# Bounding the number of indirect DMAs in flight on the gpsimd queue (page scatter and combine gather)

A Trainium2 kernel in raw Bass, reviewed for correctness before it was run.

## The reference

~~~python
import numpy as np
import jax
import jax.numpy as jnp
def _softmax(x, axis=-1):
    return jax.nn.softmax(x, axis=axis)
def _gelu(x):
    return jax.nn.gelu(x, approximate=True)
def _silu(x):
    return jax.nn.silu(x)
def _sigmoid(x):
    return jax.nn.sigmoid(x)
def _layernorm(x, axis=-1, eps=1e-05):
    m = jnp.mean(x, axis=axis, keepdims=True)
    v = jnp.var(x, axis=axis, keepdims=True)
    return (x - m) / jnp.sqrt(v + eps)
def _scatter_add(tgt, idx, src, axis=0):
    return tgt.at[idx].add(src)
def _segment_sum(src, seg, n):
    return jax.ops.segment_sum(src, seg, n)
kernel_name = 'mk_adaln_d1_jaxref_r8_268de6'
def setup_inputs(seed: int=0):
    np.random.seed(seed)
    _w = jnp.asarray
    def _L0_attn_setup():
        import jax, jax.numpy as jnp
        import numpy as np
        B, L, D = (4, 512, 128)
        DS, EXP, DC = (16, 2, 4)
        DI = EXP * D
        K_SYM = max(3, 2 * DC + 1)
        def _linear(x, w, b):
            return jnp.einsum('blc,oc->blo', x, w) + b
        def _dwconv(x, kernel, bias, pad_l, pad_r):
            y = jax.lax.conv_general_dilated(x.transpose(0, 2, 1), kernel, window_strides=(1,), padding=[(pad_l, pad_r)], dimension_numbers=('NCH', 'OIH', 'NCH'), feature_group_count=x.shape[-1])
            return y.transpose(0, 2, 1) + bias
        def _rmsnorm(x, w, eps=1e-06):
            scale = jax.lax.rsqrt(jnp.mean(x * x, axis=-1, keepdims=True) + eps)
            return w * x * scale
        key = jax.random.key(seed)
        ks = jax.random.split(key, 12)
        def n(k, shape, s=0.02):
            return jax.random.normal(k, shape, jnp.float32) * s
        return {'x': jax.random.normal(ks[0], (B, L, D), jnp.float32), 'norm_w': jnp.ones((D,), jnp.float32), 'in_w': n(ks[1], (2 * DI, D)), 'in_b': jnp.zeros((2 * DI,), jnp.float32), 'dwa_k': n(ks[2], (DI, 1, DC)), 'dwa_b': jnp.zeros((DI,), jnp.float32), 'A': n(ks[3], (DI, DS)), 'Bm': n(ks[4], (DS, DI)), 'sym_k': n(ks[5], (DI, 1, K_SYM)), 'sym_b': jnp.zeros((DI,), jnp.float32), 'pw_w': n(ks[6], (DI, DI)), 'pw_b': jnp.zeros((DI,), jnp.float32), 'ha_w': n(ks[7], (DI // 2, DI)), 'ha_b': jnp.zeros((DI // 2,), jnp.float32), 'hb_w': n(ks[8], (DI // 2, DI)), 'hb_b': jnp.zeros((DI // 2,), jnp.float32), 'fuse_w': n(ks[9], (DI, DI)), 'fuse_b': jnp.zeros((DI,), jnp.float32), 'out_w': n(ks[10], (D, DI)), 'out_b': jnp.zeros((D,), jnp.float32)}
    _L0_attn_in = _L0_attn_setup()
    def _L0_ffn_setup():
        import jax, jax.numpy as jnp
        import numpy as np
        NUM_EXPERTS = 160
        TOP_K = 8
        ROUTED_SCALE = 2.5
        HIDDEN = 128
        INTER = 64
        key = jax.random.key(seed)
        ks = jax.random.split(key, 7)
        B, S = (1, 256)
        return {'hidden_states': jax.random.normal(ks[0], (B, S, HIDDEN), dtype=jnp.float32), 'router_w': jax.random.normal(ks[1], (NUM_EXPERTS, HIDDEN), dtype=jnp.float32) * 0.02, 'expert_bias': jnp.zeros((NUM_EXPERTS,), dtype=jnp.float32), 'w_gate': jax.random.normal(ks[2], (NUM_EXPERTS, INTER, HIDDEN), dtype=jnp.float32) * 0.02, 'w_down': jax.random.normal(ks[3], (NUM_EXPERTS, HIDDEN, INTER), dtype=jnp.float32) * 0.02, 'w_gate_shared': jax.random.normal(ks[4], (INTER, HIDDEN), dtype=jnp.float32) * 0.02, 'w_down_shared': jax.random.normal(ks[5], (HIDDEN, INTER), dtype=jnp.float32) * 0.02}
    _L0_ffn_in = _L0_ffn_setup()
    _L0_c = _w((lambda *s: np.random.randn(*s).astype(np.float32) * 0.05)(4, 128))
    _L0_wmod = _w((lambda *s: np.random.randn(*s).astype(np.float32) * 0.05)(128, 6 * 128) * 128 ** (-0.5))
    _d = {'L0_attn_x': _L0_attn_in['x'], 'L0_attn_norm_w': _L0_attn_in['norm_w'], 'L0_attn_in_w': _L0_attn_in['in_w'], 'L0_attn_in_b': _L0_attn_in['in_b'], 'L0_attn_dwa_k': _L0_attn_in['dwa_k'], 'L0_attn_dwa_b': _L0_attn_in['dwa_b'], 'L0_attn_A': _L0_attn_in['A'], 'L0_attn_Bm': _L0_attn_in['Bm'], 'L0_attn_sym_k': _L0_attn_in['sym_k'], 'L0_attn_sym_b': _L0_attn_in['sym_b'], 'L0_attn_pw_w': _L0_attn_in['pw_w'], 'L0_attn_pw_b': _L0_attn_in['pw_b'], 'L0_attn_ha_w': _L0_attn_in['ha_w'], 'L0_attn_ha_b': _L0_attn_in['ha_b'], 'L0_attn_hb_w': _L0_attn_in['hb_w'], 'L0_attn_hb_b': _L0_attn_in['hb_b'], 'L0_attn_fuse_w': _L0_attn_in['fuse_w'], 'L0_attn_fuse_b': _L0_attn_in['fuse_b'], 'L0_attn_out_w': _L0_attn_in['out_w'], 'L0_attn_out_b': _L0_attn_in['out_b'], 'L0_ffn_router_w': _L0_ffn_in['router_w'], 'L0_ffn_expert_bias': _L0_ffn_in['expert_bias'], 'L0_ffn_w_gate': _L0_ffn_in['w_gate'], 'L0_ffn_w_down': _L0_ffn_in['w_down'], 'L0_ffn_w_gate_shared': _L0_ffn_in['w_gate_shared'], 'L0_ffn_w_down_shared': _L0_ffn_in['w_down_shared'], 'L0_c': _L0_c, 'L0_wmod': _L0_wmod}
    _x0 = _d['L0_attn_x']
    _d['L0_attn_x'] = jax.random.normal(jax.random.fold_in(jax.random.key(seed), 1), (4, 512, 128), dtype=_x0.dtype)
    del _x0
    return _d
def reference(L0_attn_x, L0_attn_norm_w, L0_attn_in_w, L0_attn_in_b, L0_attn_dwa_k, L0_attn_dwa_b, L0_attn_A, L0_attn_Bm, L0_attn_sym_k, L0_attn_sym_b, L0_attn_pw_w, L0_attn_pw_b, L0_attn_ha_w, L0_attn_ha_b, L0_attn_hb_w, L0_attn_hb_b, L0_attn_fuse_w, L0_attn_fuse_b, L0_attn_out_w, L0_attn_out_b, L0_ffn_router_w, L0_ffn_expert_bias, L0_ffn_w_gate, L0_ffn_w_down, L0_ffn_w_gate_shared, L0_ffn_w_down_shared, L0_c, L0_wmod):
    def _L0_attn_ref(x, norm_w, in_w, in_b, dwa_k, dwa_b, A, Bm, sym_k, sym_b, pw_w, pw_b, ha_w, ha_b, hb_w, hb_b, fuse_w, fuse_b, out_w, out_b):
        import jax, jax.numpy as jnp
        import numpy as np
        B, L, D = (4, 512, 128)
        DS, EXP, DC = (16, 2, 4)
        DI = EXP * D
        K_SYM = max(3, 2 * DC + 1)
        def _linear(x, w, b):
            return jnp.einsum('blc,oc->blo', x, w) + b
        def _dwconv(x, kernel, bias, pad_l, pad_r):
            y = jax.lax.conv_general_dilated(x.transpose(0, 2, 1), kernel, window_strides=(1,), padding=[(pad_l, pad_r)], dimension_numbers=('NCH', 'OIH', 'NCH'), feature_group_count=x.shape[-1])
            return y.transpose(0, 2, 1) + bias
        def _rmsnorm(x, w, eps=1e-06):
            scale = jax.lax.rsqrt(jnp.mean(x * x, axis=-1, keepdims=True) + eps)
            return w * x * scale
        residual = x
        h = _rmsnorm(x, norm_w)
        h = _linear(h, in_w, in_b)
        gate, val = (h[..., :DI], h[..., DI:])
        gate = jax.nn.sigmoid(gate)
        a = _dwconv(val, dwa_k, dwa_b, 1, 2)
        a = jnp.einsum('bld,ds->bls', a, A)
        a = jnp.einsum('bls,sd->bld', a, Bm)
        b = _dwconv(val, sym_k, sym_b, K_SYM // 2, K_SYM // 2)
        b = jax.nn.silu(b)
        b = _linear(b, pw_w, pw_b)
        a = _linear(a, ha_w, ha_b)
        b = _linear(b, hb_w, hb_b)
        y = jnp.concatenate([a, b], axis=-1)
        y = _linear(y, fuse_w, fuse_b)
        y = gate * y
        y = _linear(y, out_w, out_b)
        return residual + y
    def _L0_ffn_ref(hidden_states, router_w, expert_bias, w_gate, w_down, w_gate_shared, w_down_shared):
        import jax, jax.numpy as jnp
        import numpy as np
        NUM_EXPERTS = 160
        TOP_K = 8
        ROUTED_SCALE = 2.5
        HIDDEN = 128
        INTER = 64
        B, S, H = hidden_states.shape
        x = hidden_states.reshape(-1, H)
        T = x.shape[0]
        logits = x @ router_w.T + expert_bias[None, :]
        probs = jax.nn.sigmoid(logits)
        top_w, top_idx = jax.lax.top_k(probs, TOP_K)
        top_w = top_w / (jnp.sum(top_w, axis=-1, keepdims=True) + 1e-09)
        top_w = top_w * ROUTED_SCALE
        combine = jnp.zeros((T, NUM_EXPERTS), dtype=x.dtype)
        combine = combine.at[jnp.arange(T)[:, None], top_idx].set(top_w)
        h1 = jax.nn.silu(jnp.einsum('th,eih->eti', x, w_gate))
        h1w = h1 * combine.T[:, :, None]
        routed = jnp.einsum('eti,ehi->th', h1w, w_down)
        shared = jax.nn.silu(x @ w_gate_shared.T) @ w_down_shared.T
        return (routed + shared).reshape(B, S, H)
    x = L0_attn_x
    mod = (_silu(L0_c) @ L0_wmod).reshape(L0_c.shape[0], 6, 1, -1)
    sa, ca, ga, sb, cb, gb = (mod[:, 0], mod[:, 1], mod[:, 2], mod[:, 3], mod[:, 4], mod[:, 5])
    ga = (2 * (ga >= 0) - 1) * jnp.maximum(jnp.abs(ga), 0.25)
    gb = (2 * (gb >= 0) - 1) * jnp.maximum(jnp.abs(gb), 0.25)
    h = _layernorm(x, axis=-1) * (1 + ca) + sa
    x = x + ga * _L0_attn_ref(h, L0_attn_norm_w, L0_attn_in_w, L0_attn_in_b, L0_attn_dwa_k, L0_attn_dwa_b, L0_attn_A, L0_attn_Bm, L0_attn_sym_k, L0_attn_sym_b, L0_attn_pw_w, L0_attn_pw_b, L0_attn_ha_w, L0_attn_ha_b, L0_attn_hb_w, L0_attn_hb_b, L0_attn_fuse_w, L0_attn_fuse_b, L0_attn_out_w, L0_attn_out_b)
    h = _layernorm(x, axis=-1) * (1 + cb) + sb
    x = x + gb * _L0_ffn_ref(h, L0_ffn_router_w, L0_ffn_expert_bias, L0_ffn_w_gate, L0_ffn_w_down, L0_ffn_w_gate_shared, L0_ffn_w_down_shared)
    return x
_drawn_inputs = setup_inputs
def setup_inputs(seed=0):
    import zlib
    import numpy as np
    out = dict(_drawn_inputs(seed))
    spreads = {'L0_attn_norm_w': (1.0, 0.6),
     'L0_attn_in_b': (0.0, 0.8),
     'L0_attn_dwa_b': (0.0, 0.8),
     'L0_attn_sym_b': (0.0, 0.8),
     'L0_attn_pw_b': (0.0, 0.8),
     'L0_attn_ha_b': (0.0, 0.8),
     'L0_attn_hb_b': (0.0, 0.8),
     'L0_attn_fuse_b': (0.0, 0.8),
     'L0_attn_out_b': (0.0, 1.67),
     'L0_ffn_expert_bias': (0.0, 0.8)}
    factors = {'L0_attn_in_w': 8.0,
     'L0_attn_dwa_k': 8.0,
     'L0_attn_A': 8.0,
     'L0_attn_Bm': 8.0,
     'L0_attn_sym_k': 8.0,
     'L0_attn_pw_w': 8.0,
     'L0_attn_ha_w': 8.0,
     'L0_attn_hb_w': 8.0,
     'L0_attn_fuse_w': 8.0,
     'L0_attn_out_w': 8.0,
     'L0_ffn_router_w': 8.0,
     'L0_ffn_w_gate': 8.0,
     'L0_ffn_w_down': 8.0,
     'L0_ffn_w_gate_shared': 8.0,
     'L0_ffn_w_down_shared': 8.0}
    for name, (base, spread) in spreads.items():
        noise = np.random.default_rng([zlib.crc32(name.encode()), seed]).standard_normal(out[name].shape)
        drawn = base * np.exp(spread * noise) if base else spread * noise
        out[name] = jnp.asarray(drawn.astype(out[name].dtype))
    for name, factor in factors.items():
        out[name] = (out[name] * factor).astype(out[name].dtype)
    return out
~~~

## The kernel before

This version passed the check below.

Parts that the change does not touch are left out, as marked.

~~~python
from contextlib import ExitStack
import concourse.bass as bass
from concourse import mybir
F32 = mybir.dt.float32
F16 = mybir.dt.float16
I32 = mybir.dt.int32
U32 = mybir.dt.uint32
ALU = mybir.AluOpType
ACT = mybir.ActivationFunctionType
AX = mybir.AxisListType
P = 128
B, L, D = 4, 512, 128
DI = 2 * D
ML = DI // P
DS, DC = 16, 4
KS = 9
PADL = KS // 2
NT = L // P
E, TOPK, INTER = 160, 8, 64
ROUTED_SCALE = 2.5
PAIRS = E // 2
WS = 16.0
ES = 64.0
GROUPS = ((0,), (1, 2), (3,))
PARTS = len(GROUPS)
PART = [h for h, g in enumerate(GROUPS) for _ in g]
PLACE = [i for g in GROUPS for i, _ in enumerate(g)]
ENDS = [g[-1] for g in GROUPS]
T0 = 64
GP = 4
SLOTS = 2 * GP * T0
STATIC = PAIRS // GP
OPAGES = [len(g) * L * TOPK // T0 for g in GROUPS]
OVER = [n // (2 * GP) for n in OPAGES]
STEPS = [STATIC + n for n in OVER]
G0 = [sum(STEPS[:h]) for h in range(PARTS)]
O0 = [sum(OVER[:h]) for h in range(PARTS)]
XOV = E * T0
XROWS = [n * SLOTS for n in STEPS]
BIG = 32768.0
TBL = [sum(11 if len(g) > 1 else 7 for g in GROUPS[:h]) for h in range(PARTS + 1)]
XRING = 4
GRING = 2
WCOLS = 1024
PIECES = PAIRS * P // WCOLS
ZCOLS = 4096
ZEROS = [n * 2 * D // P // ZCOLS for n in XROWS]
SYMQ = 3
SPLIT = (6, 3)
NEWTON = 12
MAGIC = float(3 * 2 ** 22)
BITS = 1597463007.0
V = {}
_at = 0
for _n, _w in (("norm_w", 1), ("in_b", 4), ("dwa_b", ML), ("sym_b", ML), ("pw_b", ML),
               ("ha_b", 1), ("hb_b", 1), ("dwa_k", ML * DC), ("sym_k", ML * KS), ("A", ML * DS), ("BmT", ML * DS),
               ("cT", B), ("jcol", 1), ("phalf", 1), ("iota", E)):
    V[_n] = (_at, _w)
    _at += _w
NV = _at
M = {}
_at = 0
for _n, _w in (("in_wT", 2 * DI), ("inv", ML * D), ("haT", ML * P), ("hbT", ML * P),
               ("pw", ML * DI), ("fuseT", ML * DI)):
    M[_n] = (_at, _w)
    _at += _w
NM = _at
C = {}
_at = 0
for _n, _w in (("id", P), ("triu", P), ("ones", P), ("ones2", P), ("nthr", P), ("thr", E), ("isym", L), ("idwa", L)):
    C[_n] = (_at, _w)
    _at += _w
NCST = _at
def walk(setup, att, piece, table, step, comb):
    setup(0)
    att(0, "stat")
    setup(1)
    att(0, "norm")
    setup(2)
    att(0, "square")
    setup(3)
    att(0, "rms")
    setup(4)
    att(0, "low")
    att(0, "turn")
    setup(5)
    att(0, "conv0a")
    setup(6)
    att(0, "conv0b")
    att(0, "silu0")
    att(0, "wo")
    att(0, "conv1a")
    att(0, "conv1b")
    setup(7)
    att(0, "silu1")
    att(0, "gate")
    att(0, "orow")
    att(0, "base")
    att(1, "stat")
    piece(0, 4, 0, 0)
    att(1, "norm")
    piece(0, 0, 0, 1)
    att(0, "ya")
    setup(8)
    att(1, "square")
    att(1, "rms")
    att(1, "low")
    piece(4, 6, 1, 1)
    ahead = 0
    def early(n):
        nonlocal ahead
        for i in range(ahead, ahead + n):
            step(0, i)
        ahead += n
    for c in range(B):
        more = c + 1 < B
        now = ((0, 0, 0, 0), (0, 0, 0, 0), (2, 1, 1, 2), (3, 3, 2, 3))[c]
        front = more and c > 0
        if front:
            att(c + 1, "norm")
            att(c + 1, "square")
            att(c + 1, "base")
        att(c, "yb")
        if front:
            att(c + 1, "rms")
            att(c + 1, "low")
        elif more:
            att(c + 1, "base")
        att(c, "o")
        if c and c - 1 in ENDS:
            table(ENDS.index(c - 1), 1)
        if more:
            att(c + 1, "turn")
        if c == 1:
            piece(0, 0, 6, 7)
        early(now[0])
        att(c, "h2")
        if more:
            att(c + 1, "conv0a")
        early(now[1])
        if c == 0:
            setup(9)
        att(c, "sign")
        att(c, "turn2")
        att(c, "logit")
        if more:
            att(c + 1, "conv0b")
        if c:
            att(c - 1, "wk")
            if more:
                att(c + 1, "conv1a")
        else:
            setup(10)
        att(c, "mask")
        if c == 0:
            piece(6, 10, 1, 2)
            att(c + 1, "conv1a")
        if more:
            att(c + 1, "conv1b")
            att(c + 1, "silu0")
            att(c + 1, "silu1")
        early(now[2])
        if more:
            att(c + 1, "ya")
        att(c, "page")
        early(now[3])
        if more:
            att(c + 1, "gate")
            att(c + 1, "wo")
        att(c, "weigh")
        if more:
            att(c + 1, "orow")
        if c == 0:
            setup(11)
            piece(0, 0, 2, 6)
        elif c == 1:
            piece(0, 0, 7, 10)
        if c in ENDS:
            table(ENDS.index(c), 0)
    table(PARTS - 1, 1)
    att(B - 1, "wk")
    for i in range(ahead, STEPS[0] + 2):
        step(0, i)
    done = 0
    for h in range(1, PARTS):
        at = {1: {10: 1, 15: 2, 20: 3, 24: 4}, 2: {5: 5, 9: 6, 12: 7, 16: 8, 19: 9, 23: 10, 26: 11}}[h]
        for i in range(STEPS[h] + 2):
            step(h, i)
            while done < at.get(i, 0):
                comb(done)
                done += 1
    for n in range(done, B * NT):
        comb(n)
def build(nc, x, vecs, mats, wmod_d, outT_d, consts, rows, frow_d, symT, rsgT, sdT, idf_c, wg_d, wd_d, out):
    xs = [nc.dram_tensor(f"xs{h}", (XROWS[h], 2 * D), F16, kind="Internal").ap() for h in range(PARTS)]
    ys = [nc.dram_tensor(f"ys{h}", (XROWS[h], D), I32, kind="Internal").ap() for h in range(PARTS)]
    with ExitStack() as ctx:
        def sb(name, shape, dt=F32):
            return ctx.enter_context(nc.sbuf_tensor(name, shape, dt))
        def sem(name):
            return ctx.enter_context(nc.semaphore(name))
        bank = [ctx.enter_context(nc.psum_tensor(f"bank{i}", [P, 512], F32)) for i in range(8)]
        TB, A1, A2, A3, A4, XB, UB, YB = bank
        TBh, XBh = TB[:].bitcast(F16), XB[:].bitcast(F16)
        wg_h, wg_l = sb("wg_h", [P, PAIRS * P], F16), sb("wg_l", [P, PAIRS * P], F16)
        wd = sb("wd", [P, PAIRS * P])
        vec = sb("vec", [P, NV])
        cst = sb("cst", [P, NCST], F16)
        idf = sb("idf", [P, P])
        outT = sb("outT", [P, ML, D])
        rsg = sb("rsg", [P, E + INTER])
        rT, sgT = rsg[:, 0:E], rsg[:, E:E + INTER]
        sdf = sb("sdf", [INTER, P])
        win_h, win_l = sb("win_h", [P, DI], F16), sb("win_l", [P, DI], F16)
        wc_h, wc_l = sb("wc_h", [P, KS * DI], F16), sb("wc_l", [P, KS * DI], F16)
        wa_h, wa_l = sb("wa_h", [P, DC * DI], F16), sb("wa_l", [P, DC * DI], F16)
        wb = sb("wb", [P, ML, DI])
        wo = [sb(f"wo{i}", [P, ML, D]) for i in range(2)]
        brow = sb("brow", [P, E + D])
# ... lines 220 to 241 left out
        key = [sb(f"key{i}", [P, NT, E]) for i in range(2)]
        mx = sb("mx", [P, NT, TOPK])
        scb = key[0][:].rearrange("p n e -> p (n e)")[:, 0:B * P].rearrange("p (b r) -> p b r", b=B)
        junk = [t1[:].rearrange("p n d -> p (n d)")[:, E * i:E * (i + 1)] for i in range(3)]
        mask = sb("mask", [P, NT, E], F16)
        past = t1[:].rearrange("p n d -> p (n d)")[:, 0:2 * E].rearrange("p (n e) -> p n e", n=2)
        kx = [sb(f"kx{i}", [P, NT, TOPK]) for i in range(2)]
        wk = sb("wk", [P, NT, TOPK])
        idx = sb("idx", [P, B * NT, TOPK], U32)
        wt = sb("wt", [P, B * NT, TOPK])
        sm = [sb(f"sm{i}", [P, NT]) for i in range(2)]
        sme, rs = sb("sme", [P, NT]), sb("rs", [P, NT])
# ... lines 254 to 262 left out
        ones_e, held, fresh, jump = (sb(n, [P, E]) for n in ("ones_e", "held", "fresh", "jump"))
        otl = held
        tcol = sb("tcol", [P, 8])
        par_b = sb("par_b", [P, P])
        sel = [sb(f"sel{i}", [P, OPAGES[i]]) for i in range(PARTS)]
        tab = [sb(f"tab{i}", [1, OPAGES[i]], I32) for i in range(PARTS)]
        xg = [pool_a[:, 512 * i:512 * (i + 1)].bitcast(F16).rearrange("p (q d) -> p q d", q=GP) for i in range(XRING)]
        xT = [pool_a[:, 2048 + 512 * i:2560 + 512 * i].bitcast(F16).rearrange("p (a s) -> p a s", a=2)
              for i in range(2)]
        mat = pool_a
        pool_b = sb("pool_b", [P, 2048])
        ysb = [pool_b[:, 1024 * i:1024 * (i + 1)].rearrange("p (q d) -> p q d", d=D) for i in range(2)]
        wmod = pool_b[:, 0:6 * D]
        frow = pool_b[0:1, 6 * D:1024]
        gmag, gsgn = (pool_b[:, 1024 + i * DI:1024 + (i + 1) * DI].rearrange("p (k d) -> p k d", k=2) for i in range(2))
        pool_c = sb("pool_c", [P, 2048])
        yg = [pool_c[:, 1024 * i:1024 * (i + 1)].rearrange("p (k d) -> p k d", k=TOPK) for i in range(GRING)]
        zero = pool_c[:].bitcast(F16)
        dum = sb("dum", [P, 1])
        zo, ot = sb("zo", [P, D]), [sb(f"ot{i}", [P, D]) for i in range(2)]
        pool_d = sb("pool_d", [P, 2048])
        go = [pool_d[:, 512 * i:512 * (i + 1)] for i in range(2)]
        bd_all = pool_d[:, 1024:2048]
        bd = [bd_all[:, 512 * i:512 * (i + 1)].rearrange("p (q s) -> p q s", q=GP) for i in range(2)]
        gmat, qmat = pool_d[:, 0:P], pool_d[:, P:P + DI]
        waf = pool_d[:, 384:640]
        ak, a1, bm4 = (pool_d[:, 640 + i * DI:640 + (i + 1) * DI].rearrange("p (m k) -> p m k", m=ML) for i in range(3))
        bzc, byc, jbc = (pool_d[:, 1408 + 64 * i:1472 + 64 * i] for i in range(3))
        scol = pool_d[:, 1600:1728].rearrange("p (m k) -> p m k", m=ML)
        one64, jb = pool_d[0:1, 1728:1792], pool_d[:, 1792:1793]
        wzT = h2T[:].rearrange("p (q d) -> p q d", q=DC)
        def v(name, i=0, n=1):
            at = V[name][0] + i
            return vec[:, at:at + n]
        def m(name, i=0, n=None):
            at, w = M[name]
            return mat[:, at + i:at + (w if n is None else i + n)]
        def k(name, rows=P):
            at, w = C[name]
            return cst[0:rows, at:at + w]
        ebias, outb = brow[0:64, 0:E], brow[0:64, E:E + D]
        s = {n: sem(n) for n in (
            "ld_vec ld_wmod ld_mat ld_outT ld_cst ld_rows ld_frow ld_sym ld_rsg ld_sd ld_idf ld_wd w_hi w_lo pool_zero x_in0 x_in1 x_in2 x_in3 "
            "zeroed0 zeroed1 zeroed2 zset pads wz_zero one_set bd_zero scb_set mod_ps mod_half mod_set wo_set "
            "ak_set fold1 fold1_sb jb_set fold2 fold2_sb fold3 fold3_sb cols_set wk_ps rout_set wa_hi wa_lo rows_ps rows_hi rows_lo "
            "wb_ps wb_set sc_ps sc_hi sc_lo nws_set winf_set win_hi win_lo sym_set wc_hi wc_lo rr_set table_set "
            "stats aggr nb_set t1_set newton h_set hn_set sq_set u_set base_set sdg_set hr_hi hr_lo hnT_ps hnT_set conv_ps s_set gate_ps gate_set "
            "y_ps gy_set o_ps x2_set stats2 aggr2 nb2_set t2_set hm_set h2_set hl_hi hl_lo h2T_ps h2T_set lg_ps pr_set sh_ps ss_set "
            "mx_set rp_set mask_set rk_ps rank_read pg past_set kx_set idx_set wk_set sm_set rs_set "
            "wt_set sd_ps t3_set one_e init_set state "
            "tbl tbl_ps tbl_ps2 tab_set sel_set "
            "tr_ps xT_set up_ps g_set gm_set dn_ps y_set y1_set st_y0 st_y1 scat0 scat1 scat2 scat3 "
            "gath0 gath1 yw comb_read z_set ot_set out_st0 out_st1"
        ).split()}
        s |= {f"ld_wg{i}": sem(f"ld_wg{i}") for i in range(PIECES // 2)}
        ld_x = [sem(f"ld_x{i}") for i in range(XRING)]
        ov = out.rearrange("b (n p) d -> (b n) p d", p=P)
        def bc(ap, n):
            return ap.rearrange("p (t o) -> p t o", o=1).broadcast_to([P, ap.shape[1], n])
        def over(ap, n):
            return ap.rearrange("p (o e) -> p o e", o=1).broadcast_to([P, n, ap.shape[1]])
        def modr(c, j, n=NT):
            return mod[:, c:c + 1, j * D:(j + 1) * D].broadcast_to([P, n, D])
        def row(c, j):
            return mod[:, c, j * D:(j + 1) * D]
        def nth(c, what):
            return {"rstd": 2 if c else 0, "rms": 1 + 2 * c, "rstd2": 9 if c == B - 1 else 4 + 2 * c}[what]
        def landed(g, ring):
            return 16 * (g // ring + 1)
        def nothing(*_):
            return None
        def on_act(h_, n):
            return h_ == 0 and n < STATIC
        block = ctx.enter_context(nc.Block())
        @block.sync
        def _(sp):
            sp.dma_start(vec[:], vecs).then_inc(s["ld_vec"], 16)
            xv = x.rearrange("b (n p) d -> b p n d", p=P)
            def load_chunk(c):
                sp.dma_start(res[:, c * NT:(c + 1) * NT], xv[c]).then_inc(s[f"x_in{c}"], 16)
            load_chunk(0)
            sp.dma_start(wmod, wmod_d).then_inc(s["ld_wmod"], 16)
            sp.dma_start(mat[:, 0:NM], mats).then_inc(s["ld_mat"], 16)
            sp.dma_start(symr, symT.broadcast_to([P, KS * DI])).then_inc(s["ld_sym"], 16)
            sp.dma_start(idf[:], idf_c).then_inc(s["ld_idf"], 16)
            sp.dma_start(cst[:], consts).then_inc(s["ld_cst"], 16)
            sp.dma_start(outT[:], outT_d.rearrange("p (m d) -> p m d", m=ML)).then_inc(s["ld_outT"], 16)
            sp.dma_start(brow[:], rows.broadcast_to([P, E + D])).then_inc(s["ld_rows"], 16)
            sp.dma_start(frow, frow_d).then_inc(s["ld_frow"], 16)
            load_chunk(1)
            sp.dma_start(rsg[:], rsgT).then_inc(s["ld_rsg"], 16)
            sp.dma_start(sdf[:], sdT).then_inc(s["ld_sd"], 16)
            load_chunk(2)
            load_chunk(3)
            for i in range(PIECES):
                sp.dma_start(wd[:, i * WCOLS:(i + 1) * WCOLS], wg_d[:, i * WCOLS:(i + 1) * WCOLS]).then_inc(s[f"ld_wg{i // 2}"], 16)
            def clear(h_):
                of = xs[h_].rearrange("(p r) d -> p (r d)", p=P)
                for q in range(ZEROS[h_]):
                    sp.dma_start(of[:, q * ZCOLS:(q + 1) * ZCOLS], zero).then_inc(s[f"zeroed{h_}"], 16)
            sp.wait_ge(s["zset"], 1)
            clear(0)
            for i in range(PIECES):
                sp.wait_ge(s["w_lo"], i + 1)
                sp.dma_start(wd[:, i * WCOLS:(i + 1) * WCOLS], wd_d[:, i * WCOLS:(i + 1) * WCOLS]).then_inc(s["ld_wd"], 16)
                if i == 5:
                    clear(1)
            clear(2)
            def load(h_, i):
                g = G0[h_] + i
                r = g % XRING
                if g >= XRING:
                    sp.wait_ge(s["tr_ps"], g - XRING + 1)
                sp.dma_start(xg[r], xs[h_][i * SLOTS:(i + 1) * SLOTS].rearrange("(q p) d -> p q d", p=P))\
                    .then_inc(ld_x[r], 16)
            def store(h_, i):
                g = G0[h_] + i
                sp.wait_ge(s["y_set"], g + 1)
                if i >= STATIC:
                    sp.wait_ge(s["y1_set"], O0[h_] + i - STATIC + 1)
                p_ = P if i < STATIC else T0
                sp.dma_start(ys[h_][i * SLOTS:(i + 1) * SLOTS].rearrange("(q p) d -> p q d", p=p_),
                             ysb[g % 2][0:p_, 0:SLOTS // p_].bitcast(I32)).then_inc(s[f"st_y{g % 2}"], 16)
            def step(h_, i):
                if i == 0:
                    for c in GROUPS[h_]:
                        sp.wait_ge(s[f"scat{c}"], 16 * NT * TOPK)
                    if h_ == 0:
                        sp.wait_ge(s["wb_set"], 1)
                    for n in range(3):
                        load(h_, n)
                if i + 3 < STEPS[h_]:
                    load(h_, i + 3)
                if i >= 2:
                    store(h_, i - 2)
            def comb(n):
                sp.wait_ge(s["ot_set"], n + 1)
                sp.dma_start(ov[n], ot[n % 2][:]).then_inc(s[f"out_st{n % 2}"], 16)
            walk(nothing, nothing, nothing, nothing, step, comb)
            for i in range(2):
                sp.wait_ge(s[f"out_st{i}"], 16 * B * NT // 2)
        @block.gpsimd
        def _(pool):
            g = nc.gpsimd
            for i in range(2):
                g.memset(hnT[i][:, :, 0:PADL], 0.0).then_inc(s["pads"], 1)
                g.memset(hnT[i][:, :, PADL + L:], 0.0).then_inc(s["pads"], 1)
            def setup(n):
                if n == 0:
                    g.memset(ones_e[:], 1.0).then_inc(s["one_e"], 1)
                    pool.wait_ge(s["pool_zero"], 1)
                    for i in (4, 36):
                        g.memset(one64[:, i:i + 1], 1.0).then_inc(s["one_set"], 1)
                    pool.wait_ge(s["ld_vec"], 16)
                    for mm in range(ML):
                        for q in range(DC):
                            g.tensor_scalar(ak[:, mm, 32 * q:32 * q + DS], v("A", mm * DS, DS),
                                            v("dwa_k", mm * DC + q), None, ALU.mult)
                            g.tensor_copy(bm4[:, mm, 32 * q:32 * q + DS], v("BmT", mm * DS, DS))
                        for q in (0, 32):
                            g.tensor_scalar(scol[:, mm, q:q + KS], v("sym_k", mm * KS, KS), v("in_b", ML + mm), None,
                                            ALU.mult)
                            g.tensor_copy(scol[:, mm, q + KS:q + KS + 1], v("sym_b", mm))
                        last = g.tensor_copy(a1[:, mm, 32:32 + DS], v("A", mm * DS, DS))
                    last.then_inc(s["ak_set"], 1)
            def att(c, n):
                if n == "page":
                    h_ = PART[c]
                    if PLACE[c] == 0:
                        pool.wait_ge(s[f"zeroed{h_}"], 16 * ZEROS[h_])
                    pool.wait_ge(s["hl_lo"], c + 1)
                    for t in (2, 3, 0, 1):
                        if t % 2 == 0:
                            pool.wait_ge(s["idx_set"], 2 * c + 2 - t // 2)
                        for q in range(TOPK):
                            g.indirect_dma_start(xs[h_], bass.IndirectOffsetOnAxis(ap=idx[:, c * NT + t, q:q + 1], axis=0),
                                                 hl[c % 2][:, t, :], None).then_inc(s[f"scat{c}"], 16)
            def comb(n):
                h_ = PART[n // NT]
                if n % NT == 0 and PLACE[n // NT] == 0:
                    last = G0[h_] + STEPS[h_] - 1
                    for q in (last - 1, last):
                        pool.wait_ge(s[f"st_y{q % 2}"], landed(q, 2))
                if n == 0:
                    for i in range(PARTS):
                        pool.wait_ge(s[f"zeroed{i}"], 16 * ZEROS[i])
                if n >= GRING:
                    pool.wait_ge(s["comb_read"], n - GRING + 1)
                for q in range(TOPK):
                    g.indirect_dma_start(yg[n % GRING][:, q, :].bitcast(I32), None, ys[h_],
                                         bass.IndirectOffsetOnAxis(ap=idx[:, n, q:q + 1], axis=0))\
                        .then_inc(s[f"gath{n % GRING}"], 16)
            walk(setup, att, nothing, nothing, nothing, comb)
        @block.scalar
        def _(act):
            a = nc.scalar.activation
            def rows_of(b):
                act.wait_ge(s["mod_ps"], 2 * b + 1)
                a(mod[:, b, 0:512], XB[:], ACT.Copy).then_inc(s["mod_half"], 1)
                act.wait_ge(s["mod_ps"], 2 * b + 2)
                a(mod[:, b, 512:768], UB[:, 0:256], ACT.Copy).then_inc(s["mod_half"], 1)
            def taps_hi(q):
                w = slice(q * KS * DI // SYMQ, (q + 1) * KS * DI // SYMQ)
                act.wait_ge(s["sym_set"], q + 1)
                a(wc_h[:, w], symr[:, w], ACT.Copy).then_inc(s["wc_hi"], 1)
            def setup(n):
                if n == 0:
                    act.wait_ge(s["ld_vec"], 16)
                    a(scb, v("cT", 0, B).rearrange("p (b o) -> p b o", o=1).broadcast_to([P, B, P]), ACT.Silu)\
                        .then_inc(s["scb_set"], 1)
                    rows_of(0)
                elif n == 2:
                    rows_of(1)
                elif n == 4:
                    taps_hi(0)
                    taps_hi(1)
                elif n == 5:
                    taps_hi(2)
                    act.wait_ge(s["sc_ps"], 1)
                    a(rsym[0:32], A3[0:32, 0:DI], ACT.Copy, scale=ES)
                    a(tmp_h[32:64, 0], A3[32:64, 0:DI], ACT.Copy, scale=ES).then_inc(s["sc_hi"], 1)
                    act.wait_ge(s["winf_set"], 2)
                    a(win_h[:], winf[:, 0:DI], ACT.Copy).then_inc(s["win_hi"], 1)
                elif n == 7:
                    act.wait_ge(s["nws_set"], 2)
                    for i, bk in enumerate((XB, UB)):
                        act.wait_ge(s["wk_ps"], i + 1)
                        a(wa_h[:, 512 * i:512 * (i + 1)], bk[:], ACT.Identity, scale=nws[:, 0:1]).then_inc(s["wa_hi"], 1)
                    act.wait_ge(s["rows_ps"], 1)
                    a(rdwa[0:32], YB[0:32, 256:512], ACT.Copy, scale=WS)
                    a(tmp_h[32:64, 1], YB[32:64, 256:512], ACT.Copy, scale=WS).then_inc(s["rows_hi"], 1)
                    act.wait_ge(s["wb_ps"], 1)
                    a(wb[:].rearrange("p m o -> p (m o)"), TB[:], ACT.Copy, scale=WS).then_inc(s["wb_set"], 1)
                elif n == 8:
                    act.wait_ge(s["ld_rows"], 16)
                    a(rrtr[0:32], ebias[0:32], ACT.Copy, scale=ES)
                    a(tmp_h[32:64, 2, 0:E], ebias[32:64], ACT.Copy, scale=ES).then_inc(s["rr_set"], 1)
                elif n == 9:
                    rows_of(2)
                elif n == 10:
                    rows_of(3)
            def piece(i0, i1, *_):
                for i in range(i0, i1):
                    w = slice(i * WCOLS, (i + 1) * WCOLS)
                    act.wait_ge(s[f"ld_wg{i // 2}"], 32)
                    a(wg_h[:, w], wd[:, w], ACT.Copy, scale=ES).then_inc(s["w_hi"], 1)
            def att(c, n):
                if n == "norm":
                    act.wait_ge(s["nb_set"], 1 + (c > 0))
                    act.wait_ge(s["base_set"], c)
                    if c >= 2:
                        act.wait_ge(s["kx_set"], 2 * (c - 1))
                    for t in range(NT):
                        w = slice(c * NT + t, c * NT + t + 1)
                        last = a(t1[:, t, :], res[:, c * NT + t, :], ACT.Identity, bias=nb[:, w], scale=rstd[:, w])
                    last.then_inc(s["t1_set"], 1)
                elif n == "square":
                    act.wait_ge(s["hn_set"], c + 1)
                    for t in range(NT):
                        last = a(hr_h[:, t, :], h[:, t, :], ACT.Square, scale=D ** -0.5, accum_out=ms[:, t:t + 1])
                    last.then_inc(s["sq_set"], 1)
                elif n == "rms":
                    act.wait_ge(s["newton"], NEWTON * (nth(c, "rms") + 1))
                    for t in range(NT):
                        a(hr_h[:, t, :], h[:, t, :], ACT.Identity, scale=rms[:, t:t + 1]).then_inc(s["hr_hi"], 1)
                elif n == "orow":
                    act.wait_ge(s["rout_set"], 3 * c + 1)
                    a(rout[c % 2][0:32], obg[0:32], ACT.Copy, scale=ES)
                    a(ro_t[32:64], obg[32:64], ACT.Copy, scale=ES).then_inc(s["rout_set"], 1)
                elif n == "turn":
                    act.wait_ge(s["pads"], 4)
                    act.wait_ge(s["hnT_ps"], c + 1)
                    if c >= 2:
                        act.wait_ge(s["y_ps"], 2 * (c - 2) + 2)
                    a(hnT[c % 2][:, :, PADL:PADL + L], TBh.rearrange("p (a l) -> p a l", a=2), ACT.Copy)\
                        .then_inc(s["hnT_set"], 1)
                elif n in ("silu0", "silu1"):
                    q = int(n[4])
                    if c:
                        act.wait_ge(s["y_ps"], 2 * c)
                    act.wait_ge(s["conv_ps"], c * ML + q + 1)
                    a(s32[:, q, :], (A1, A2)[q][:], ACT.Silu, scale=1.0 / ES).then_inc(s["s_set"], 1)
                elif n == "gate":
                    if c:
                        act.wait_ge(s["o_ps"], c)
                    for q in range(ML):
                        act.wait_ge(s["gate_ps"], c * ML + q + 1)
                        a(gate[:, q, :], (A3, A4)[q][:], ACT.Tanh, bias=inb2[:, q:q + 1], scale=0.5 / ES)\
                            .then_inc(s["gate_set"], 1)
                elif n == "h2":
                    act.wait_ge(s["nb2_set"], c + 1)
                    act.wait_ge(s["base_set"], min(c + 2, B))
                    for t in range(NT):
                        a(t1[:, t, :], res[:, c * NT + t, :], ACT.Identity, bias=nb2[:, t:t + 1],
                          scale=rstd2[:, t:t + 1]).then_inc(s["t2_set"], 1)
                elif n == "sign":
                    a(dum[:], v("phalf"), ACT.Sigmoid).then_inc(s["table_set"], 1)
                elif n == "turn2":
                    if c >= 2:
                        act.wait_ge(s[f"scat{c - 2}"], 16 * NT * TOPK)
                    act.wait_ge(s["h2_set"], c * 2 + 2)
                    a(hl[c % 2][:, :, 0:D], h[:], ACT.Copy).then_inc(s["hl_hi"], 1)
                    act.wait_ge(s["h2T_ps"], c + 1)
                    a(h2T[:], TB[:], ACT.Copy).then_inc(s["h2T_set"], 1)
                elif n == "logit":
                    if c >= 2:
                        act.wait_ge(s["wk_set"], (c - 1) * NT * TOPK)
                    for q in range(2):
                        act.wait_ge(s["lg_ps"], 2 * c + q + 1)
                        a(pr[c % 2][:, 2 * q:2 * q + 2, :],
                          (A4, A3)[q][:, 0:2 * E].rearrange("p (n e) -> p n e", n=2),
                          ACT.Sigmoid).then_inc(s["pr_set"], 1)
                    act.wait_ge(s["sh_ps"], c + 1)
                    if c:
                        act.wait_ge(s["sd_ps"], c)
                    a(ss32[:], TB[0:INTER, :], ACT.Silu).then_inc(s["ss_set"], 1)
            def step(h_, i):
                if i < STEPS[h_]:
                    g = G0[h_] + i
                    act.wait_ge(s["tr_ps"], g + 1)
                    if g >= 2:
                        act.wait_ge(s["up_ps"], g - 1)
                    a(xT[g % 2].rearrange("p a s -> p (a s)"), XBh, ACT.Copy).then_inc(s["xT_set"], 1)
                if 1 <= i <= STEPS[h_]:
                    g = G0[h_] + i - 1
                    b = g % 2
                    act.wait_ge(s["up_ps"], g + 1)
                    if g >= 2:
                        act.wait_ge(s["dn_ps"], g - 1)
                    if g == 0:
                        act.wait_ge(s["bd_zero"], 1)
                    if i - 1 < STATIC:
                        u = UB[:].rearrange("p (q s) -> p q s", q=GP)
                        for half in range(2):
                            p_ = slice(64 * half, 64 * half + 64)
                            last = a(bd[b][p_, :, p_], u[p_, :, p_], ACT.Silu, scale=1.0 / ES)
                        last.then_inc(s["g_set"], 1)
                    else:
                        a(go[b], UB[:], ACT.Silu, scale=1.0 / ES).then_inc(s["g_set"], 1)
                if i >= 2 and on_act(h_, i - 2):
                    g = G0[h_] + i - 2
                    act.wait_ge(s["dn_ps"], g + 1)
                    if g >= 2:
                        act.wait_ge(s[f"st_y{g % 2}"], landed(g - 2, 2))
                    a(ysb[g % 2][:, 0:GP].rearrange("p q d -> p (q d)"), YB[:], ACT.Copy).then_inc(s["y_set"], 1)
                if i - 2 >= STATIC:
                    g = G0[h_] + i - 2
                    act.wait_ge(s["dn_ps"], g + 1)
                    act.wait_ge(s[f"st_y{g % 2}"], landed(g - 2, 2))
                    a(ysb[g % 2][0:T0, GP:2 * GP].rearrange("p q d -> p (q d)"), A1[0:T0], ACT.Copy).then_inc(s["y1_set"], 1)
            walk(setup, att, piece, nothing, step, nothing)
        @block.vector
        def _(dve):
            e = nc.vector
            def newton(dst, src, eps, n):
                at, w = NEWTON * n, src.shape[1]
                v_, q_, i_ = nv[:, 0:w], nq[:, 0:w], ni[:, 0:w]
                e.tensor_scalar(v_, src, eps, None, ALU.add).then_inc(s["newton"], 1)
                dve.wait_ge(s["newton"], at + 1)
                e.tensor_scalar(i_, v_.bitcast(I32), 1, None, ALU.logical_shift_right).then_inc(s["newton"], 1)
                dve.wait_ge(s["newton"], at + 2)
                e.tensor_scalar(dst.bitcast(I32), i_, -1.0, BITS, ALU.mult, ALU.add).then_inc(s["newton"], 1)
                for i in range(3):
                    dve.wait_ge(s["newton"], at + 3 + 3 * i)
                    e.tensor_tensor(q_, dst, dst, ALU.mult).then_inc(s["newton"], 1)
# ... lines 628 to 738 left out
            def att(c, n):
# ... lines 740 to 829 left out
                elif n == "wk":
# ... lines 831 to 833 left out
                    for t in range(NT):
                        for q in range(TOPK):
                            done = (c * NT + t) * TOPK + q
                            if t * TOPK + q >= 3:
                                dve.wait_ge(s["wk_set"], done - 2)
                            e.scalar_tensor_tensor(out=junk[(t * TOPK + q) % 3], in0=key[b][:, t, :],
                                                   scalar=kx[b][:, t, q:q + 1], in1=pr[b][:, t, :], op0=ALU.is_equal,
                                                   op1=ALU.mult, accum_out=wk[:, t, q:q + 1]).then_inc(s["wk_set"], 1)
# ... lines 842 to 845 left out
                    dve.wait_ge(s["rs_set"], 2 * c + 2)
                    dve.wait_ge(s["wk_set"], (c + 1) * NT * TOPK)
                    e.tensor_tensor(wt[:, tiles, :], wk[:], bc(rs[:], TOPK), ALU.mult).then_inc(s["wt_set"], 1)
                elif n == "mask":
                    b = c % 2
# ... lines 851 to 977 left out
            def comb(n):
                y = yg[n % GRING]
                at = 3 * n
                dve.wait_ge(s[f"gath{n % GRING}"], 16 * TOPK * (n // GRING + 1))
                dve.wait_ge(s["wt_set"], n // NT + 1)
                e.tensor_tensor(y, y, bc(wt[:, n, :], D), ALU.mult).then_inc(s["yw"], 1)
# ... lines 984 to 998 left out
        def _(pe):
# ... lines 1000 to 1075 left out
            def att(c, n):
                hn = hnT[c % 2]
                if n == "turn":
# ... lines 1079 to 1082 left out
                    elif c >= 2:
                        pe.wait_ge(s["t3_set"], c - 1)
                        if c - 2 in ENDS:
                            pe.wait_ge(s["sel_set"], ENDS.index(c - 2) + 1)
                    for a, t_ in enumerate((hr_h, hr_l)):
                        for t in range(NT):
# ... lines 1089 to 1263 left out
_W = "L0_attn_"
_F = "L0_ffn_"
def kernel(**inputs):
# ... lines 1267 to 1275 left out
    vecs = np.concatenate([blocks(t) for t in (
        w["norm_w"], w["in_b"], w["dwa_b"], w["sym_b"], w["pw_b"], w["ha_b"], w["hb_b"],
        w["dwa_k"], w["sym_k"], w["A"], w["Bm"].T, a["L0_c"].T)]
        + [p + E, (p >= 64).astype(np.float32), np.tile(np.arange(E, dtype=np.float32), (P, 1))], 1)
# ... lines 1280 to 1306 left out
    args = [nc.dram_tensor(n, t.shape, mybir.dt.from_np(t.dtype), kind="ExternalInput").ap()
            for n, t in arrays.items()]
    out = nc.dram_tensor("out_dram", (B, L, D), F32, kind="ExternalOutput").ap()
# ... lines 1310 to 1313 left out
~~~

## The change

The gpsimd stream issues the 32 row scatters of a chunk and the 8 row gathers of an output tile back to back. The change introduces `FLIGHT = 2` and makes the stream wait, before each further indirect DMA, until all but the last `FLIGHT` of those already issued have been counted on their own completion semaphore. This limits the descriptors queued at one time, and reuses the existing `scat{c}` and `gath{i}` counters without new semaphores. The consumers' waits and all addresses stay as they were.

~~~diff
--- before.py
+++ after.py
@@ -40,8 +40,9 @@
 BIG = 32768.0
 TBL = [sum(11 if len(g) > 1 else 7 for g in GROUPS[:h]) for h in range(PARTS + 1)]
 XRING = 4
 GRING = 2
+FLIGHT = 2
 WCOLS = 1024
 PIECES = PAIRS * P // WCOLS
 ZCOLS = 4096
 ZEROS = [n * 2 * D // P // ZCOLS for n in XROWS]
@@ -434,8 +435,11 @@
                     for t in (2, 3, 0, 1):
                         if t % 2 == 0:
                             pool.wait_ge(s["idx_set"], 2 * c + 2 - t // 2)
                         for q in range(TOPK):
+                            issued = (2, 3, 0, 1).index(t) * TOPK + q
+                            if issued > FLIGHT:
+                                pool.wait_ge(s[f"scat{c}"], 16 * (issued - FLIGHT))
                             g.indirect_dma_start(xs[h_], bass.IndirectOffsetOnAxis(ap=idx[:, c * NT + t, q:q + 1], axis=0),
                                                  hl[c % 2][:, t, :], None).then_inc(s[f"scat{c}"], 16)
             def comb(n):
                 h_ = PART[n // NT]
@@ -448,8 +452,11 @@
                         pool.wait_ge(s[f"zeroed{i}"], 16 * ZEROS[i])
                 if n >= GRING:
                     pool.wait_ge(s["comb_read"], n - GRING + 1)
                 for q in range(TOPK):
+                    issued = n // GRING * TOPK + q
+                    if q > FLIGHT:
+                        pool.wait_ge(s[f"gath{n % GRING}"], 16 * (issued - FLIGHT))
                     g.indirect_dma_start(yg[n % GRING][:, q, :].bitcast(I32), None, ys[h_],
                                          bass.IndirectOffsetOnAxis(ap=idx[:, n, q:q + 1], axis=0))\
                         .then_inc(s[f"gath{n % GRING}"], 16)
             walk(setup, att, nothing, nothing, nothing, comb)
~~~

## The check

The check is the build for the chip, then a run in the instruction-level simulator with its race detector on. The run must end, and the outputs must be finite and agree with the reference within bounds. The ways it can end:

A. it passes
B. a data race: two accesses to the same memory (SBUF, PSUM or DRAM) that nothing orders, a PSUM bank conflict among them
C. a semaphore race: a wait that different increments can meet, or an increment or clear that is not ordered with a wait and can change what the wait sees
D. deadlock or hang: instructions wait on each other for ever, whether the build finds the cycle, the simulator stops, or the run times out
E. NaN or inf turns up in an output or on the way
F. wrong values: finite, but they differ from the reference by more than the check allows
G. a read of memory that was never written or still holds another tile's data, or an access out of bounds
H. the build refuses the kernel: no space, an operand or instruction that the hardware rules do not allow, or a check of the builder such as low-precision accumulation
I. the chip stops the program with an error

## The review, before the run

**Data and addresses.** No operand changes. The scatter still reads `hl[c % 2][:, t, :]` and `idx[:, c * NT + t, q:q + 1]`, after `idx_set` and `hl_lo`. The gather still writes `yg[n % GRING][:, q, :]`, after `comb_read`. The edit adds only waits on the issuing stream, so it removes no ordering. Data races, uninitialised reads, numerics, space and operand rules are as in the version that passed.

**Consumers.** The readers wait for whole totals, which stay sound:
- Sync waits for `scat{c}` at `16 * NT * TOPK` = 512.
- The scalar engine waits for the same total of `scat{c - 2}` before it overwrites `hl`.
- The vector engine waits for `gath` at `16 * TOPK * (n // GRING + 1)`, that is 128, 256 and so on.

**Deadlock.**
- In `page`, `issued` runs 0..31 in the order t = 2, 3, 0, 1. The largest new wait is 16 * 29 = 464, when 31 scatters worth 496 have been issued.
- In `comb`, `issued = n // GRING * TOPK + q` counts the DMAs already issued on `gath{n % GRING}`. For n = 2, q = 3 it is 11, and the wait is 144 against 176 issued.
- Every target is below what has already been issued, and those DMAs need nothing later from gpsimd. There is no cycle.

**Start of each gather lap.** Gather n waits for `comb_read` at n - 1. That read of tile n - 2 followed a wait for the full lap, so the semaphore stands at exactly 128 * (n // 2) when the lap starts. Nothing leaks from one lap into the next. The doubt lies inside a lap.

**The new waits: least trust.** In `att(0, "page")` with t = 2, scatters q = 0, 1, 2 are issued with no wait between them, all incrementing `scat0`. At q = 3, `issued` is 3, so the stream runs `pool.wait_ge(s["scat0"], 16)`.

Three DMAs are then in flight, and together they can contribute 48. The value 16 can be scatter 0 complete, scatter 1 complete, or partial counts from all three. Nothing orders those increments.

The Trainium skill's page "DMA: Bandwidth & Descriptors" says that each participating engine posts its own +1. It also says that DMAs on one queue are not ordered in completion, and that two DMAs in flight on one semaphore can let a threshold pass early. Its advice is one semaphore per in-flight slot.

The same holds for every later trip:
- At q = 4 the wait is for 32 while up to three scatters are still open.
- There are 29 such waits per chunk.
- In `comb`, q = 3..7 gives five per tile. The first is `gath0` at 16 with three gathers outstanding.

A wait for everything issued, or one semaphore per slot, would be unambiguous. A lag of two on a shared counter is not.

The pattern resembles `dve.wait_ge(s["wk_set"], done - 2)`. There the increments come from instructions of one engine, which complete in order. DMA completions have no such order.

The rest of the visible kernel avoids partial waits on a DMA counter:
- Weight pieces come in pairs, `ld_wg{i // 2}`, and both pieces of a pair wait for 32.
- Input chunks have `x_in0..3`, the clears have `zeroed0..2`, and the ring loads have one semaphore per slot.
- `st_y` and `out_st` are split by parity.

That layout is what a detector requires when it demands that one fixed set of increments satisfies each wait. The new waits are the only visible ones that break it.

**Does it matter that no data hangs on the wait?** The throttle guards only queue depth, so values would be right in any completion order. A detector that judges semaphores judges the wait itself, so that does not excuse it. The version passes only if the simulator treats completions on the gpsimd queue as strictly ordered, which no line here supports.

Chances: A 17%, B 3%, C 75%, D 2%, E 0.5%, F 0.5%, G 0.5%, H 1%, I 0.5%.

Forecast: C

## The result

The version failed with a semaphore race.

~~~text
SemaphoreRace: Pool (I-607) waits for semaphore $232 scat0 >= 16, which can be met by Pool (I-598) (incremented it to 16) and also by Pool (I-604) (incremented it to 48): on hardware the wait may pass after either.
~~~

## The repair

A later version passed the same check. Against the failing version:

~~~diff
--- before.py
+++ after.py
@@ -35,19 +35,19 @@
 STEPS = [STATIC + n for n in OVER]
 G0 = [sum(STEPS[:h]) for h in range(PARTS)]
 O0 = [sum(OVER[:h]) for h in range(PARTS)]
 XOV = E * T0
 XROWS = [n * SLOTS for n in STEPS]
 BIG = 32768.0
 TBL = [sum(11 if len(g) > 1 else 7 for g in GROUPS[:h]) for h in range(PARTS + 1)]
 XRING = 4
 GRING = 2
-FLIGHT = 2
+FLIGHT = 3
 WCOLS = 1024
 PIECES = PAIRS * P // WCOLS
 ZCOLS = 4096
 ZEROS = [n * 2 * D // P // ZCOLS for n in XROWS]
 SYMQ = 3
 SPLIT = (6, 3)
 NEWTON = 12
 MAGIC = float(3 * 2 ** 22)
 BITS = 1597463007.0
@@ -306,36 +306,38 @@
             "ld_vec ld_wmod ld_mat ld_outT ld_cst ld_rows ld_frow ld_sym ld_rsg ld_sd ld_idf ld_wd w_hi w_lo pool_zero x_in0 x_in1 x_in2 x_in3 "
             "zeroed0 zeroed1 zeroed2 zset pads wz_zero one_set bd_zero scb_set mod_ps mod_half mod_set wo_set "
             "ak_set fold1 fold1_sb jb_set fold2 fold2_sb fold3 fold3_sb cols_set wk_ps rout_set wa_hi wa_lo rows_ps rows_hi rows_lo "
             "wb_ps wb_set sc_ps sc_hi sc_lo nws_set winf_set win_hi win_lo sym_set wc_hi wc_lo rr_set table_set "
             "stats aggr nb_set t1_set newton h_set hn_set sq_set u_set base_set sdg_set hr_hi hr_lo hnT_ps hnT_set conv_ps s_set gate_ps gate_set "
             "y_ps gy_set o_ps x2_set stats2 aggr2 nb2_set t2_set hm_set h2_set hl_hi hl_lo h2T_ps h2T_set lg_ps pr_set sh_ps ss_set "
             "mx_set rp_set mask_set rk_ps rank_read pg past_set kx_set idx_set wk_set sm_set rs_set "
             "wt_set sd_ps t3_set one_e init_set state "
             "tbl tbl_ps tbl_ps2 tab_set sel_set "
-            "tr_ps xT_set up_ps g_set gm_set dn_ps y_set y1_set st_y0 st_y1 scat0 scat1 scat2 scat3 "
-            "gath0 gath1 yw comb_read z_set ot_set out_st0 out_st1"
+            "tr_ps xT_set up_ps g_set gm_set dn_ps y_set y1_set st_y0 st_y1 scat0 scat1 scat2 "
+            "gath0 gath1 gath2 yw comb_read z_set ot_set out_st0 out_st1"
         ).split()}
         s |= {f"ld_wg{i}": sem(f"ld_wg{i}") for i in range(PIECES // 2)}
         ld_x = [sem(f"ld_x{i}") for i in range(XRING)]
         ov = out.rearrange("b (n p) d -> (b n) p d", p=P)
         def bc(ap, n):
             return ap.rearrange("p (t o) -> p t o", o=1).broadcast_to([P, ap.shape[1], n])
         def over(ap, n):
             return ap.rearrange("p (o e) -> p o e", o=1).broadcast_to([P, n, ap.shape[1]])
         def modr(c, j, n=NT):
             return mod[:, c:c + 1, j * D:(j + 1) * D].broadcast_to([P, n, D])
         def row(c, j):
             return mod[:, c, j * D:(j + 1) * D]
         def nth(c, what):
             return {"rstd": 2 if c else 0, "rms": 1 + 2 * c, "rstd2": 9 if c == B - 1 else 4 + 2 * c}[what]
         def landed(g, ring):
             return 16 * (g // ring + 1)
+        def of_flight(n, i):
+            return 16 * len(range(i, n, FLIGHT))
         def nothing(*_):
             return None
         def on_act(h_, n):
             return h_ == 0 and n < STATIC
         block = ctx.enter_context(nc.Block())
         @block.sync
         def _(sp):
             sp.dma_start(vec[:], vecs).then_inc(s["ld_vec"], 16)
             xv = x.rearrange("b (n p) d -> b p n d", p=P)
@@ -380,20 +382,20 @@
                 g = G0[h_] + i
                 sp.wait_ge(s["y_set"], g + 1)
                 if i >= STATIC:
                     sp.wait_ge(s["y1_set"], O0[h_] + i - STATIC + 1)
                 p_ = P if i < STATIC else T0
                 sp.dma_start(ys[h_][i * SLOTS:(i + 1) * SLOTS].rearrange("(q p) d -> p q d", p=p_),
                              ysb[g % 2][0:p_, 0:SLOTS // p_].bitcast(I32)).then_inc(s[f"st_y{g % 2}"], 16)
             def step(h_, i):
                 if i == 0:
-                    for c in GROUPS[h_]:
-                        sp.wait_ge(s[f"scat{c}"], 16 * NT * TOPK)
+                    for q in range(FLIGHT):
+                        sp.wait_ge(s[f"scat{q}"], of_flight((ENDS[h_] + 1) * NT * TOPK, q))
                     if h_ == 0:
                         sp.wait_ge(s["wb_set"], 1)
                     for n in range(3):
                         load(h_, n)
                 if i + 3 < STEPS[h_]:
                     load(h_, i + 3)
                 if i >= 2:
                     store(h_, i - 2)
             def comb(n):
@@ -430,41 +432,41 @@
                 if n == "page":
                     h_ = PART[c]
                     if PLACE[c] == 0:
                         pool.wait_ge(s[f"zeroed{h_}"], 16 * ZEROS[h_])
                     pool.wait_ge(s["hl_lo"], c + 1)
                     for t in (2, 3, 0, 1):
                         if t % 2 == 0:
                             pool.wait_ge(s["idx_set"], 2 * c + 2 - t // 2)
                         for q in range(TOPK):
-                            issued = (2, 3, 0, 1).index(t) * TOPK + q
-                            if issued > FLIGHT:
-                                pool.wait_ge(s[f"scat{c}"], 16 * (issued - FLIGHT))
+                            n_ = (c * NT + (2, 3, 0, 1).index(t)) * TOPK + q
+                            if n_ >= FLIGHT:
+                                pool.wait_ge(s[f"scat{n_ % FLIGHT}"], of_flight(n_, n_ % FLIGHT))
                             g.indirect_dma_start(xs[h_], bass.IndirectOffsetOnAxis(ap=idx[:, c * NT + t, q:q + 1], axis=0),
-                                                 hl[c % 2][:, t, :], None).then_inc(s[f"scat{c}"], 16)
+                                                 hl[c % 2][:, t, :], None).then_inc(s[f"scat{n_ % FLIGHT}"], 16)
             def comb(n):
                 h_ = PART[n // NT]
                 if n % NT == 0 and PLACE[n // NT] == 0:
                     last = G0[h_] + STEPS[h_] - 1
                     for q in (last - 1, last):
                         pool.wait_ge(s[f"st_y{q % 2}"], landed(q, 2))
                 if n == 0:
                     for i in range(PARTS):
                         pool.wait_ge(s[f"zeroed{i}"], 16 * ZEROS[i])
                 if n >= GRING:
                     pool.wait_ge(s["comb_read"], n - GRING + 1)
                 for q in range(TOPK):
-                    issued = n // GRING * TOPK + q
-                    if q > FLIGHT:
-                        pool.wait_ge(s[f"gath{n % GRING}"], 16 * (issued - FLIGHT))
+                    n_ = n * TOPK + q
+                    if n_ >= FLIGHT:
+                        pool.wait_ge(s[f"gath{n_ % FLIGHT}"], of_flight(n_, n_ % FLIGHT))
                     g.indirect_dma_start(yg[n % GRING][:, q, :].bitcast(I32), None, ys[h_],
                                          bass.IndirectOffsetOnAxis(ap=idx[:, n, q:q + 1], axis=0))\
-                        .then_inc(s[f"gath{n % GRING}"], 16)
+                        .then_inc(s[f"gath{n_ % FLIGHT}"], 16)
             walk(setup, att, nothing, nothing, nothing, comb)
         @block.scalar
         def _(act):
             a = nc.scalar.activation
             def rows_of(b):
                 act.wait_ge(s["mod_ps"], 2 * b + 1)
                 a(mod[:, b, 0:512], XB[:], ACT.Copy).then_inc(s["mod_half"], 1)
                 act.wait_ge(s["mod_ps"], 2 * b + 2)
                 a(mod[:, b, 512:768], UB[:, 0:256], ACT.Copy).then_inc(s["mod_half"], 1)
@@ -560,19 +562,20 @@
                     act.wait_ge(s["nb2_set"], c + 1)
                     act.wait_ge(s["base_set"], min(c + 2, B))
                     for t in range(NT):
                         a(t1[:, t, :], res[:, c * NT + t, :], ACT.Identity, bias=nb2[:, t:t + 1],
                           scale=rstd2[:, t:t + 1]).then_inc(s["t2_set"], 1)
                 elif n == "sign":
                     a(dum[:], v("phalf"), ACT.Sigmoid).then_inc(s["table_set"], 1)
                 elif n == "turn2":
                     if c >= 2:
-                        act.wait_ge(s[f"scat{c - 2}"], 16 * NT * TOPK)
+                        for i in range(FLIGHT):
+                            act.wait_ge(s[f"scat{i}"], of_flight((c - 1) * NT * TOPK, i))
                     act.wait_ge(s["h2_set"], c * 2 + 2)
                     a(hl[c % 2][:, :, 0:D], h[:], ACT.Copy).then_inc(s["hl_hi"], 1)
                     act.wait_ge(s["h2T_ps"], c + 1)
                     a(h2T[:], TB[:], ACT.Copy).then_inc(s["h2T_set"], 1)
                 elif n == "logit":
                     if c >= 2:
                         act.wait_ge(s["wk_set"], (c - 1) * NT * TOPK)
                     for q in range(2):
                         act.wait_ge(s["lg_ps"], 2 * c + q + 1)
@@ -979,19 +982,20 @@
                     g = G0[h_] + i - 2
                     dve.wait_ge(s["dn_ps"], g + 1)
                     if g >= 2:
                         dve.wait_ge(s[f"st_y{g % 2}"], landed(g - 2, 2))
                     p_ = P if i - 2 < STATIC else T0
                     e.tensor_copy(ysb[g % 2][0:p_, 0:GP].rearrange("p q d -> p (q d)"), YB[0:p_]).then_inc(s["y_set"], 1)
             def comb(n):
                 y = yg[n % GRING]
                 at = 3 * n
-                dve.wait_ge(s[f"gath{n % GRING}"], 16 * TOPK * (n // GRING + 1))
+                for i in range(FLIGHT):
+                    dve.wait_ge(s[f"gath{i}"], of_flight((n + 1) * TOPK, i))
                 dve.wait_ge(s["wt_set"], n // NT + 1)
                 e.tensor_tensor(y, y, bc(wt[:, n, :], D), ALU.mult).then_inc(s["yw"], 1)
                 dve.wait_ge(s["yw"], at + 1)
                 e.tensor_tensor(y[:, 0:4], y[:, 0:4], y[:, 4:8], ALU.add).then_inc(s["yw"], 1)
                 dve.wait_ge(s["yw"], at + 2)
                 e.tensor_tensor(y[:, 0:2], y[:, 0:2], y[:, 2:4], ALU.add).then_inc(s["yw"], 1)
                 dve.wait_ge(s["yw"], at + 3)
                 e.tensor_tensor(zo[:], y[:, 0], y[:, 1], ALU.add).then_inc(s["comb_read"], 1)
                 dve.wait_ge(s["comb_read"], n + 1)
~~~

## Which parts matter

Each of these was run through the same check:

- only the part of the repair at lines 44 to 44 (from `FLIGHT = 2`) of the failing version: failed with a semaphore race, as before
- only the part of the repair at lines 333 to 390 (from `def nothing(*_):`) of the failing version: failed with a semaphore race, as before
- the repair without its part at lines 44 to 44 (from `FLIGHT = 2`) of the failing version: passed the check
- the repair without its part at lines 456 to 461 (from `issued = n // GRING * TOPK + q`) of the failing version: failed with a semaphore race ("SemaphoreRace: Pool (I-1141) waits for semaphore $235 gath0 >= 16, which can be met by Pool (I-1129) (incremented it to 16) and also by Pool (I-1138) (incremented it to 64): on hardware the wait may pass after either.")
- the repair without its part at lines 569 to 988 (from `act.wait_ge(s[f"scat{c - 2}"], 16 * NT * TOPK)`) of the failing version: deadlocked ("DeadlockException: Deadlock detected! / simulate(): machine quiescent with 17 timeline(s) still parked — deadlock: /   core 0 I-138: parked on SemWait { wait: SyncWait { sync_type: semaphore, id: 228, ant_name: Some("y_set"), wait_mode: sem_ge_imm, wait_value: Some(2), wait_reg: None }, receive_overhead_ns: 0 }")

## Why

**The fault.** In `att(c, "page")` all 32 scatters of a chunk increment one semaphore, `scat{c}`. The new lines make the stream wait in the middle of that series:

`if issued > FLIGHT:`
`pool.wait_ge(s[f"scat{c}"], 16 * (issued - FLIGHT))`

With `FLIGHT = 2` the first wait comes at `issued` = 3, which is t = 2, q = 3, and its target is 16. It is the only trip of chunk 0 with that target, so it is the reported wait on `scat0 >= 16`. Three scatters have been issued by then with no wait between them. In the simulated order they raise the counter to 16, 32 and 48. The message names the increments to 16 and to 48, which are the first and the third.

No wait orders the completions of these three DMAs. By the tool's message the third's increment could meet the wait as well as the first's; partial counts from several of them could too. The count therefore does not say which scatter has landed. The next trips have the same form, 29 waits per chunk.

`comb` has the same fault with `gath{n % GRING}` for q = 3 to 7. The run without the repair's part at lines 456 to 461 shows it. There `FLIGHT` is 3, so the first old-style wait comes at `issued` = 4 with target 16, behind four gathers. The message names the increments to 16 and to 64.

On `scat{c}` and `gath{i}` the version before the change waited, in the code shown, for the full total of a batch, such as `16 * NT * TOPK`. Every increment is needed to reach such a total.

**What removes it.** DMA number `n_` now counts on `scat{n_ % FLIGHT}` or `gath{n_ % FLIGHT}`. Before issuing, the stream waits on that semaphore for `of_flight(n_, n_ % FLIGHT)`, which is 16 times everything already issued on it. Each semaphore then has at most one DMA in flight, and each target can be met in one way only. At `n_` = 3 the target is 16 on `scat0`, and only scatter 0 has incremented it. This is a cure: the wait now means that a particular DMA is complete.

The consumers had to follow. Sync, scalar and vector now wait on every counter, for example 176, 176 and 160 after chunk 0, which sum to 512.

Leaving out the part at lines 569 to 988 deadlocked. In `walk`, "turn2" comes before "page" in the same trip. At c = 2 the scalar stream would wait in "turn2" for `scat0` at 512, the old total of chunk 0. Chunks 0 and 1 give the new `scat0` only 22 * 16 = 352. The 32nd increment belongs to `n_` = 93, a scatter of chunk 2's own "page", which waits for `hl_lo` at 3. The writer of `hl_lo` is in a left-out part; presumably it follows the `hl` copy behind the scalar wait.

The parked `y_set >= 2` fits. The step before "turn2" at c = 2 is step 2, which brings `y_set` to 1, and sync's `store(0, 1)` needs 2.

**What has nothing to do with it.** `FLIGHT = 3` is not what cures it: alone it still raced, and the repair without it passed. By the code, the old test at 2 and the new one at 3 both aim at three DMAs in flight. The part at lines 333 to 390 (`of_flight` and sync's waits) alone also raced. It is no cure by itself, but by the code the rest of the repair calls `of_flight`, and sync's totals must match the moved increments.

**Not settled.** Nothing shows why the tool names the third or fourth increment and not the second. Waiting before each further DMA for everything issued on the one shared semaphore should also be unambiguous, but would then allow one DMA in flight (not run).

## On a chip

The early pass is real on a chip: the Trainium skill's page "DMA: Bandwidth & Descriptors" says DMAs on one queue may finish out of order and that increments of two in flight on one semaphore can fill a count early. By the code these waits limit only how many indirect DMAs are queued, and consumers wait for full totals, so the visible harm would be a looser limit and not wrong data. No chip run is shown.

## The review in hindsight

The review was right, in letter and in place. The deciding step was to count what was in flight at the first new wait, "Three DMAs are then in flight, and together they can contribute 48", and to ask which of them could supply 16. It also separated the safe full-total waits from the new partial ones, and did not let the harmless data flow excuse the wait.

One flaw is small but real. "At q = 4 the wait is for 32 while up to three scatters are still open" assumes that the wait before it worked. The review had just said that 16 could be "partial counts from all three". By that reasoning all three can still be open when the fourth is issued, so four can be open at q = 4. The throttle does not hold its own bound, which was a further argument against the change.

## What to carry to other kernels

When a change adds a wait in the middle of a series of DMAs that share a semaphore, list every DMA in flight at that point and ask whether another one's increment could meet the target. In such a series, a target below the total issued is ambiguous when nothing orders the increments that could meet it; sharing a queue does not order DMA completions. Use one semaphore per in-flight slot and wait for everything issued on it. When increments move to other semaphores, recompute every consumer's total, because one left at the old value can deadlock.
